# A change to a kernel

A Trainium2 kernel in raw Bass. Each change is traced through the code before it is run; then its result is given, and at the end why.

## The inputs

The reference program's inputs, by name, type and shape:

~~~text
L0_attn_X: float32 [4, 512, 512]
L0_attn_ln_w: float32 [512]
L0_attn_ln_b: float32 [512]
L0_attn_W_in: float32 [512, 1536]
L0_attn_W_out: float32 [512, 512]
L0_ffn_gate_w: float32 [512, 64]
L0_ffn_bias: float32 [64]
L0_ffn_w_gate: float32 [64, 512, 192]
L0_ffn_w_up: float32 [64, 512, 192]
L0_ffn_w_down: float32 [64, 192, 512]
L0_ffn_ws_gate: float32 [512, 192]
L0_ffn_ws_up: float32 [512, 192]
L0_ffn_ws_down: float32 [192, 512]
~~~

## The kernel

This version passes the check below.

~~~python
from contextlib import ExitStack
import concourse.bass as bass
import numpy as np
from concourse import mybir
F32 = mybir.dt.float32
F32R = mybir.dt.float32r
BF16 = mybir.dt.bfloat16
U32 = mybir.dt.uint32
ALU = mybir.AluOpType
ACT = mybir.ActivationFunctionType
AX = mybir.AxisListType.X
D = 512
T = 2048
NT = 16
B = 4
S = 512
NH = 16
DH = 32
E = 64
K = 6
F = 192
FH = 96
CAP = 96
NG = 8
KG = 4
ROW = D + E
EPS = 1e-5
BIG = 3.0e38
SM = float(1.0 / np.sqrt(np.float32(DH)))
C_ID, C_UT, C_LM, C_IE, C_RB, C_TK, C_N = 0, 128, 256, 320, 384, 448, 464
def shape_constants():
    c = np.zeros((128, C_N), np.float32)
    p = np.arange(128)
    c[:, C_ID:C_ID + 128] = np.eye(128)
    c[:, C_UT:C_UT + 128] = p[:, None] < np.arange(128)[None, :]
    g = np.arange(NG)
    c[:, C_LM:C_LM + 64] = (g[None, :] < g[:, None]).astype(np.float32).reshape(1, 64)
    c[:, C_IE:C_IE + 64] = np.arange(E)[None, :]
    c[:, C_RB:C_RB + 64] = E * CAP - CAP * np.arange(E)[None, :]
    c[:, C_TK:C_TK + 16] = T - (np.arange(NT)[None, :] * 128 + p[:, None])
    rot = DH // 2
    inv = (np.float32(1.0) / np.float32(10000.0) ** (np.arange(0, rot, 2, dtype=np.float32) / np.float32(rot))).astype(np.float32)
    ang = np.repeat((np.arange(S, dtype=np.float32)[:, None] * inv[None, :]).astype(np.float32), 2, axis=-1)
    r = np.zeros((DH, 2, S), np.float32)
    r[:, 0, :] = 1.0
    r[:rot, 0, :] = np.cos(ang).T
    r[:rot, 1, :] = np.sin(ang).T * np.where(np.arange(rot) % 2 == 0, -1.0, 1.0)[:, None]
    return c, np.tile(r, (4, 1, 1)).astype(np.float32)
class Queues:
    def __init__(self, nc, ctx):
        self.items = {n: [] for n in ("pe", "act", "dve", "pool", "sp")}
        self.sem = {n: ctx.enter_context(nc.semaphore("done_" + n)) for n in self.items}
        self.count = dict.fromkeys(self.items, 0)
        self.dma_count = {}
        self.dma_last = {}
    def op(self, eng, fn, *waits):
        self.count[eng] += 1
        self.items[eng].append((fn, waits, self.sem[eng], 1))
        return ("done_" + eng, self.sem[eng], self.count[eng])
    def quiet(self, eng, fn, *waits):
        self.items[eng].append((fn, waits, None, 0))
    def dma(self, eng, name, sem, fn, *waits):
        self.dma_count[name] = self.dma_count.get(name, 0) + 16
        self.items[eng].append((fn, waits, sem, 16))
        self.dma_last[name] = (name, sem, self.dma_count[name])
        return self.dma_last[name]
    def wait(self, eng, *waits):
        self.items[eng].append((None, waits, None, 0))
    def all_done(self):
        return [("done_" + n, self.sem[n], v) for n, v in self.count.items() if v] + list(self.dma_last.values())
    def emit(self, eng, e):
        seen = {}
        for fn, waits, sem, by in self.items[eng]:
            for w in waits:
                for name, s, v in (w if isinstance(w, list) else [w]):
                    if seen.get(name, 0) < v:
                        e.wait_ge(s, v)
                        seen[name] = v
            if fn is not None:
                ins = fn(e)
                if sem is not None:
                    ins.then_inc(sem, by)
def macaron_kernel(nc, X_in, ln_w, ln_b, W_in, W_out, gate_w, bias, w_gate, w_up, w_down,
                   ws_gate, ws_up, ws_down, consts, rope, out):
    x_rows = X_in.rearrange("b s d -> (b s) d")
    o_rows = out.rearrange("b s d -> (b s) d")
    with ExitStack() as ctx:
        base = 16 * 1024 + 128
        names = {}
        def at(name, off, shape, dt=F32):
            names[name] = names.get(name, 0) + 1
            return nc.alloc_sbuf_tensor_at(f"{name}_{names[name]}", shape, dt, offset=base + off)
        def sem(name):
            return ctx.enter_context(nc.semaphore(name))
        KB = 1024
        X = at("X", 0, [128, NT, D])
        cst = at("cst", 32 * KB, [128, C_N])
        utb = at("utb", 34 * KB, [128, 128], BF16)
        onb = at("onb", 34 * KB + 256, [128, 128], BF16)
        biasb = at("biasb", 34 * KB + 512, [128, E])
        lnw = at("lnw", 34 * KB + 768, [128, 4])
        lnb = at("lnb", 34 * KB + 800, [128, 4])
        gw = at("gw", 35 * KB, [128, 4, E])
        wsgu = at("wsgu", 36 * KB, [128, 4, 2, F])
        wsd = at("wsd", 42 * KB, [128, 2, D])
        A0 = 46 * KB
        ident = cst[:, C_ID:C_ID + 128]
        ps = [ctx.enter_context(nc.psum_tensor(f"ps{i}", [128, 2, 512], F32)) for i in range(4)]
        def bank(i):
            return ps[i // 2][:, i % 2, :]
        q = Queues(nc, ctx)
        op, dma = q.op, q.dma
        s_x = [sem(f"s_x{g}") for g in range(4)]
        s_c = sem("s_c")
        s_ln = sem("s_ln")
        s_fw = sem("s_fw")
        s_aw = sem("s_aw")
        tx = [dma("sp", f"x{g}", s_x[g], lambda e, g=g: e.dma_start(
            X[:, 4 * g:4 * g + 4, :], x_rows[512 * g:512 * g + 512, :].rearrange("(i p) d -> p i d", p=128)))
            for g in range(4)]
        tc = dma("act", "c", s_c, lambda e: e.dma_start(cst[:, :], consts))
        tc = dma("act", "c", s_c, lambda e: e.dma_start(biasb[:, :], bias.partition_broadcast(128)))
        tc = dma("act", "c", s_c, lambda e: e.dma_start(gw[:, :, :], gate_w.rearrange("(p c) n -> p c n", c=4)))
        tfw = dma("act", "fw", s_fw, lambda e: e.dma_start(wsgu[:, :, 0, :], ws_gate.rearrange("(p c) n -> p c n", c=4)))
        tfw = dma("act", "fw", s_fw, lambda e: e.dma_start(wsgu[:, :, 1, :], ws_up.rearrange("(p c) n -> p c n", c=4)))
        tfw = dma("act", "fw", s_fw, lambda e: e.dma_start(wsd[0:FH, :, :], ws_down.rearrange("(c p) n -> p c n", c=2)))
        tln = dma("act", "ln", s_ln, lambda e: e.dma_start(lnw[:, :], ln_w.rearrange("(p c) -> p c", c=4)))
        tln = dma("act", "ln", s_ln, lambda e: e.dma_start(lnb[:, :], ln_b.rearrange("(p c) -> p c", c=4)))
        op("dve", lambda e: e.tensor_copy(utb[:, :], cst[:, C_UT:C_UT + 128]), tc)
        tcb = op("dve", lambda e: e.memset(onb[:, :], 1.0))
        t_x = [tx[i // 4] for i in range(NT)]
        def rstd(src_var, ve, sq, r, t, wait):
            a = op("dve", lambda e: e.tensor_scalar(ve, src_var, EPS, None, ALU.add), wait)
            b = op("act", lambda e: e.activation(sq, ve, ACT.Sqrt), a)
            c = op("dve", lambda e: e.reciprocal(r, sq), b)
            c = op("dve", lambda e: e.tensor_tensor(t, r, r, ALU.mult), c)
            c = op("dve", lambda e: e.tensor_tensor(t, t, ve, ALU.mult), c)
            c = op("dve", lambda e: e.tensor_scalar(t, t, -0.5, 1.5, ALU.mult, ALU.add), c)
            return op("dve", lambda e: e.tensor_tensor(r, r, t, ALU.mult), c)
        def ffn(n, t_x):
            NR = 7
            ring = [(at("gu", A0 + r * 10 * KB, [128, 4, 2, F]), at("wd", A0 + r * 10 * KB + 6 * KB, [FH, 2, D]))
                    for r in range(NR)]
            A1 = A0 + 70 * KB
            xnT = at("xnT", A1, [128, 4, T])
            XN = at("XN", A1 + 32 * KB, [128, 4, D])
            buf = [at("buf", A1 + j * 2304, [CAP, ROW]) for j in range(4)]
            o = A1 + 4 * 2304
            bufT = [at("bufT", o + j * 1536, [128, 4, CAP]) for j in range(2)]
            sg = [at("sg", o + 3072 + j * 768, [FH, 2, CAP]) for j in range(2)]
            hT = [at("hT", o + 4608 + j * 768, [FH, 2, CAP]) for j in range(2)]
            osb = [at("osb", o + 6144 + j * 2048, [CAP, D]) for j in range(3)]
            A2 = A1 + 40 * KB
            R = [at(f"R{j}", A2 + 4 * KB * j, [128, NT, E]) for j in range(7)]
            G = [at("G", A2 + 12 * KB * j, [128, K, D]) for j in range(2)]
            SELb = at("SELb", A2 + 28 * KB, [128, NT, E], BF16)
            CUMb = at("CUMb", A2 + 30 * KB, [128, NT, E], BF16)
            keyT = at("keyT", A2 + 32 * KB, [128, T // 2])
            sgs = at("sgs", A2 + 36 * KB, [FH, 2, S])
            hTs = at("hTs", A2 + 40 * KB, [FH, 2, S])
            A3 = A2 + 44 * KB
            BS = at("BS", A3, [128, NT, 6])
            MV = at("MV", A3 + 384, [128, NT, 2])
            VE = at("VE", A3 + 512, [128, NT])
            SQ = at("SQ", A3 + 576, [128, NT])
            RS = at("RS", A3 + 640, [128, NT])
            TM = at("TM", A3 + 704, [128, NT])
            V8 = at("V8", A3 + 768, [128, NT, 8])
            I8 = at("I8", A3 + 1280, [128, NT, 8], U32)
            SLOT = at("SLOT", A3 + 1792, [128, NT, 8], U32)
            i6 = at("i6", A3 + 2304, [128, NT])
            den = at("den", A3 + 2368, [128, NT])
            lst = at("lst", A3 + 2432, [128, CAP])
            cand = at("cand", A3 + 2816, [E, 2 * CAP])
            first = at("first", A3 + 3584, [E, CAP])
            tok = at("tok", A3 + 3968, [CAP, E], U32)
            tokf = at("tokf", A3 + 4224, [CAP, E])
            assert A3 + 4480 <= 207 * KB
            xn_d = nc.dram_tensor(f"xn_d{n}", [T, ROW], F32, kind="Internal").ap()
            out_d = nc.dram_tensor(f"out_d{n}", [E * CAP, D], F32, kind="Internal").ap()
            s_ring = [sem(f"s_ring{n}_{r}") for r in range(NR)]
            s_xn = [sem(f"s_xn{n}_{r}") for r in range(4)]
            s_w = sem(f"s_w{n}")
            s_buf = [sem(f"s_buf{n}_{r}") for r in range(4)]
            s_out = [sem(f"s_out{n}_{r}") for r in range(3)]
            s_g = [sem(f"s_g{n}_{r}") for r in range(2)]
            def load(x, *waits):
                gu, wd = ring[x % NR]
                nm, s = f"ring{n}_{x % NR}", s_ring[x % NR]
                dma("sp", nm, s, lambda e: e.dma_start(gu[:, :, 0, :], w_gate[x].rearrange("(p c) f -> p c f", c=4)), *waits)
                dma("sp", nm, s, lambda e: e.dma_start(gu[:, :, 1, :], w_up[x].rearrange("(p c) f -> p c f", c=4)))
                return dma("sp", nm, s, lambda e: e.dma_start(wd[:, :, :], w_down[x].rearrange("(c p) h -> p c h", c=2)))
            t_ring = {x: load(x) for x in range(NR)}
            tb, t_evT, t_lg, t_xnd = {}, {}, {}, {}
            for g in range(4):
                tiles = range(4 * g, 4 * g + 4)
                for i in tiles:
                    tb[i] = op("dve", lambda e, i=i: e.bn_stats(BS[:, i, :], X[:, i, :]), t_x[i])
                for i in tiles:
                    tb[i] = op("dve", lambda e, i=i: e.bn_aggr(MV[:, i, :], BS[:, i, :]), tb[i])
                gs = slice(4 * g, 4 * g + 4)
                tr = rstd(MV[:, gs, 1], VE[:, gs], SQ[:, gs], RS[:, gs], TM[:, gs], tb[4 * g + 3])
                for i in tiles:
                    w = [t_evT[i - 4], t_xnd[i - 4]] if i >= 4 else []
                    tn = op("dve", lambda e, i=i: e.tensor_scalar(XN[:, i % 4, :], X[:, i, :], MV[:, i, 0:1], RS[:, i:i + 1],
                                                                  ALU.subtract, ALU.mult), tr, *w)
                    t_xnd[i] = dma("act", f"xn{n}_{i % 4}", s_xn[i % 4], lambda e, i=i: e.dma_start(
                        xn_d[128 * i:128 * i + 128, 0:D], XN[:, i % 4, :]), tn)
                    w = [t_evT[i - 2]] if i >= 2 else []
                    for c in range(4):
                        tt = op("pe", lambda e, i=i, c=c: e.transpose(bank(i % 2)[:, 128 * c:128 * c + 128], XN[:, i % 4, c:D:4], ident),
                                tn, tc, *w)
                    t_evT[i] = op("act", lambda e, i=i: e.copy(xnT[:, :, 128 * i:128 * i + 128],
                                                               bank(i % 2).rearrange("p (c t) -> p c t", c=4)), tt)
                    for c in range(4):
                        t_lg[i] = op("pe", lambda e, i=i, c=c: e.matmul(
                            bank(2 + i // 8)[:, 64 * (i % 8):64 * (i % 8) + 64],
                            xnT[:, c, 128 * i:128 * i + 128], gw[:, c, :], start=(c == 0), stop=(c == 3)), t_evT[i])
            t_hs, t_up, t_sh, t_dn, t_shc = {}, {}, {}, {}, {}
            def shared_up(gq):
                w = [t_hs[gq - 1]] if gq else []
                for j in range(4):
                    for c in range(4):
                        t_up[gq] = op("pe", lambda e, j=j, c=c: e.matmul(
                            bank(4 + j)[0:FH, :], wsgu[:, c, j // 2, FH * (j % 2):FH * (j % 2) + FH],
                            xnT[:, c, S * gq:S * gq + S], start=(c == 0), stop=(c == 3)), tfw, t_evT[4 * gq + 3], *w)
            def shared_act(gq):
                w = [t_hs[gq - 1]] if gq else []
                a = op("act", lambda e: e.activation(sgs[:, :, :], ps[2][0:FH, :, :], ACT.Silu), t_up[gq], *w)
                w = [t_dn[gq - 1]] if gq else []
                t_hs[gq] = op("dve", lambda e: e.tensor_tensor(hTs[:, :, :], sgs[:, :, :], ps[3][0:FH, :, :], ALU.mult), a, *w)
            def shared_down(gq):
                for j in range(4):
                    i = 4 * gq + j
                    w = [t_shc[i - 2]] if i >= 2 else [t_evT[NT - 1]]
                    for h in range(2):
                        t_dn[gq] = op("pe", lambda e, j=j, i=i, h=h: e.matmul(
                            bank(i % 2), hTs[:, h, 128 * j:128 * j + 128], wsd[0:FH, h, :],
                            start=(h == 0), stop=(h == 1)), t_hs[gq], *w)
                    w = [t_sh[i - 4]] if i >= 4 else [t_xnd[NT - 4 + i]]
                    t_shc[i] = op("act", lambda e, i=i: e.activation(XN[:, i % 4, :], bank(i % 2), ACT.Copy, scale=0.5), t_dn[gq], *w)
                    t_sh[i] = op("pool", lambda e, i=i: e.tensor_tensor(X[:, i, :], X[:, i, :], XN[:, i % 4, :], ALU.add), t_shc[i])
            SC, SB, P1, P2, SEL, W, P3 = [r[:, :, :] for r in R]
            flat = lambda ap: ap.rearrange("p i e -> p (i e)")
            grp = lambda ap: ap.rearrange("p i (g j) -> p (i g) j", j=8)
            bE = lambda ap: ap.unsqueeze(2).to_broadcast([128, NT, E])
            cE = lambda o: cst[:, o:o + 64].unsqueeze(1).to_broadcast([128, NT, E])
            dv = lambda fn, *w: op("dve", fn, *w)
            TT = lambda o, a, b, f: (lambda e: e.tensor_tensor(o, a, b, f))
            shared_up(0)
            t_sc = op("act", lambda e: e.activation(SC.rearrange("p (a i) e -> p a (i e)", a=2), ps[1][:, :, :], ACT.Sigmoid), t_lg[NT - 1])
            shared_act(0)
            shared_up(1)
            shared_down(0)
            t = dv(TT(SB, SC, biasb[:, :].unsqueeze(1).to_broadcast([128, NT, E]), ALU.add), t_sc, tc)
            s8 = grp(SB)
            part = lambda ap, o, m, j: flat(ap)[:, o:o + m * j].rearrange("p (m j) -> p m j", j=j)
            h1, l1 = part(P1, 0, 128, 4), part(P1, 512, 128, 4)
            h2, l2, u2 = part(P2, 0, 128, 2), part(P2, 256, 128, 2), part(P2, 512, 128, 2)
            h3, l3, u3, gsum, rank, msk, neg = (flat(P3)[:, 128 * j:128 * j + 128] for j in range(7))
            dv(TT(h1, s8[:, :, 0::2], s8[:, :, 1::2], ALU.max), t)
            t = dv(TT(l1, s8[:, :, 0::2], s8[:, :, 1::2], ALU.min), t)
            dv(TT(h2, h1[:, :, 0::2], h1[:, :, 1::2], ALU.max), t)
            dv(TT(l2, h1[:, :, 0::2], h1[:, :, 1::2], ALU.min), t)
            t = dv(TT(u2, l1[:, :, 0::2], l1[:, :, 1::2], ALU.max), t)
            t = dv(TT(l2, l2, u2, ALU.max), t)
            dv(TT(h3, h2[:, :, 0], h2[:, :, 1], ALU.max), t)
            dv(TT(l3, h2[:, :, 0], h2[:, :, 1], ALU.min), t)
            t = dv(TT(u3, l2[:, :, 0], l2[:, :, 1], ALU.max), t)
            t = dv(TT(l3, l3, u3, ALU.max), t)
            t = dv(TT(gsum, h3, l3, ALU.add), t)
            G3 = gsum.rearrange("p (i g) -> p i g", g=NG)
            ga = G3.unsqueeze(2).to_broadcast([128, NT, NG, NG])
            gb = G3.unsqueeze(3).to_broadcast([128, NT, NG, NG])
            r4 = lambda ap: ap.rearrange("p i (g j) -> p i g j", j=NG)
            dv(TT(r4(P1), ga, gb, ALU.is_gt), t)
            t = dv(TT(r4(P2), ga, gb, ALU.is_equal), t)
            t = dv(TT(P2, P2, cE(C_LM), ALU.mult), t)
            t = dv(TT(P1, P1, P2, ALU.add), t)
            t = dv(lambda e: e.tensor_reduce(rank, grp(P1), AX, ALU.add), t)
            t = dv(lambda e: e.tensor_scalar(msk, rank, float(KG), None, ALU.is_lt), t)
            t = dv(lambda e: e.tensor_scalar(neg, msk, BIG, -BIG, ALU.mult, ALU.add), t)
            bg = lambda ap: ap.unsqueeze(2).to_broadcast([128, 128, 8])
            t = dv(TT(grp(P1), s8, bg(msk), ALU.mult), t)
            t = dv(TT(grp(P1), grp(P1), bg(neg), ALU.add), t)
            shared_act(1)
            for i in range(NT):
                tv = dv(lambda e, i=i: e.max(V8[:, i, :], P1[:, i, :]), t)
            for i in range(NT):
                ti = dv(lambda e, i=i: e.max_index(I8[:, i, :], V8[:, i, :], P1[:, i, :]), tv)
            t = dv(lambda e: e.tensor_copy(i6[:, :], I8[:, :, K - 1]), ti)
            dv(TT(P2, cE(C_IE), bE(i6[:, :]), ALU.is_le), t)
            t = dv(TT(SEL, P1, bE(V8[:, :, K - 1]), ALU.is_equal), t)
            t3 = dv(TT(P3, P1, bE(V8[:, :, K - 1]), ALU.is_gt), t)
            t = dv(TT(P2, P2, SEL, ALU.mult), t)
            t_sel = dv(TT(SEL, P2, P3, ALU.add), t, t3)
            t_key = dv(TT(flat(P1).rearrange("p (i a e) -> p a i e", a=2, e=E), SEL.rearrange("p (a i) e -> p a i e", a=2),
                          cst[:, C_TK:C_TK + 16].rearrange("p (a i) -> p a i", a=2).unsqueeze(3).to_broadcast([128, 2, 8, E]),
                          ALU.mult), t_sel)
            for i in range(8):
                tp = op("pe", lambda e, i=i: e.transpose(bank(2 + i // 4)[:, 128 * (i % 4):128 * (i % 4) + 128],
                                                         flat(P1)[:, 128 * i:128 * i + 128], ident), t_key, t_sc)
            shared_up(2)
            shared_down(1)
            t = dv(TT(P2, SC, SEL, ALU.mult), t_sel)
            t = dv(lambda e: e.tensor_reduce(den[:, :], P2, AX, ALU.add), t)
            t = dv(lambda e: e.reciprocal(den[:, :], den[:, :]), t)
            t = dv(lambda e: e.scalar_tensor_tensor(out=W, in0=P2, scalar=1.25, in1=bE(den[:, :]), op0=ALU.mult, op1=ALU.mult), t)
            t_wd = dma("act", f"w{n}", s_w, lambda e: e.dma_start(xn_d[:, D:ROW].rearrange("(i p) e -> p i e", p=128), W), t)
            t_kT = dv(lambda e: e.tensor_copy(keyT[:, :].rearrange("p (a b) -> p a b", a=2), ps[1][:, :, :]), tp)
            shared_act(2)
            t = t_kT
            for r in range(CAP // 8):
                t = dv(lambda e, r=r: e.max(lst[:, 8 * r:8 * r + 8], keyT[:, :]), t)
                if r < CAP // 8 - 1:
                    t = dv(lambda e, r=r: e.match_replace(keyT[:, :], lst[:, 8 * r:8 * r + 8], keyT[:, :], 0.0), t)
                if r == 5:
                    shared_up(3)
                    shared_down(2)
                    shared_act(3)
            dv(lambda e: e.tensor_copy(cand[:, 0:CAP], lst[0:E, :]), t)
            t = dv(lambda e: e.tensor_copy(cand[:, CAP:2 * CAP], lst[E:128, :]), t)
            for r in range(CAP // 8):
                t = dv(lambda e, r=r: e.max(first[:, 8 * r:8 * r + 8], cand[:, :]), t)
                if r < CAP // 8 - 1:
                    t = dv(lambda e, r=r: e.match_replace(cand[:, :], first[:, 8 * r:8 * r + 8], cand[:, :], 0.0), t)
            tp = op("pe", lambda e: e.transpose(bank(2)[0:CAP, 0:E], first[:, :], cst[0:E, C_ID:C_ID + E]), t, t_kT)
            t = dv(lambda e: e.tensor_scalar(tokf[:, :], bank(2)[0:CAP, 0:E], -1.0, float(T), ALU.mult, ALU.add), tp)
            t_tok = dv(lambda e: e.tensor_scalar(tok[:, :], tokf[:, :], float(T - 1), None, ALU.min), t)
            shared_down(3)
            t_sb = dv(lambda e: e.tensor_copy(SELb[:, :, :], SEL), t_sel)
            t = dv(lambda e: e.memset(CUMb[:, 0, :], 0.0))
            for i in range(1, NT):
                t = dv(lambda e, i=i: e.tensor_tensor(CUMb[:, i, :], CUMb[:, i - 1, :], SELb[:, i - 1, :], ALU.add), t, t_sb)
            fb = lambda ap, h: ap[:, 8 * h:8 * h + 8, :].rearrange("p i e -> p (i e)")
            for h in range(2):
                op("pe", lambda e, h=h: e.matmul(bank(2 + h), utb[:, :], fb(SELb, h), start=True, stop=False), t, t_tok, tcb)
                tp = op("pe", lambda e, h=h: e.matmul(bank(2 + h), onb[:, :], fb(CUMb, h), start=False, stop=True), t)
            pos = ps[1][:, :, :].rearrange("p a (i e) -> p (a i) e", e=E)
            t = dv(TT(P1, cE(C_RB), pos, ALU.subtract), tp)
            t2 = dv(lambda e: e.scalar_tensor_tensor(out=flat(P2).rearrange("p (a n) -> p a n", a=2), in0=ps[1][:, :, :], scalar=float(CAP),
                                                     in1=flat(SEL).rearrange("p (a n) -> p a n", a=2), op0=ALU.is_lt, op1=ALU.mult), tp)
            t_pos = t2
            t = dv(TT(P1, P1, P2, ALU.mult), t2)
            for i in range(NT):
                tv = dv(lambda e, i=i: e.max(V8[:, i, :], P1[:, i, :]), t)
            t_slot = dv(lambda e: e.tensor_scalar(SLOT[:, :, :], V8[:, :, :], -1.0, float(E * CAP), ALU.mult, ALU.add), tv)
            t_buf, t_bT, t_gu, t_h, t_d, t_ev, t_out = {}, {}, {}, {}, {}, {}, {}
            def gather(x):
                w = [t_ev[x - 4]] if x >= 4 else [t_tok, t_wd, t_up[3]] + [t_xnd[i] for i in range(NT - 4, NT)]
                t_buf[x] = dma("pool", f"buf{n}_{x % 4}", s_buf[x % 4], lambda e: e.indirect_dma_start(
                    out=buf[x % 4][:, :], out_offset=None, in_=xn_d, in_offset=bass.IndirectOffsetOnAxis(ap=tok[:, x:x + 1], axis=0),
                    bounds_check=T - 1, oob_is_err=False), *w)
            for x in range(4):
                gather(x)
            for st in range(E + 2):
                x = st
                if x < E:
                    w = [t_bT[x - 2]] if x >= 2 else [t_shc[NT - 1]]
                    for c in range(4):
                        tt = op("pe", lambda e, x=x, c=c: e.transpose(bank(x % 2)[:, CAP * c:CAP * c + CAP],
                                                                      buf[x % 4][:, c:D:4], cst[0:CAP, C_ID:C_ID + CAP]), t_buf[x], *w)
                    w = [t_gu[x - 2]] if x >= 2 else []
                    t_bT[x] = op("act", lambda e, x=x: e.copy(bufT[x % 2][:, :, :], bank(x % 2)[:, 0:4 * CAP].rearrange("p (c t) -> p c t", c=4)), tt, *w)
                x = st - 1
                if 0 <= x < E:
                    gu, wd = ring[x % NR]
                    w = [t_h[x - 2]] if x >= 2 else [t_pos]
                    for j in range(4):
                        for c in range(4):
                            t_gu[x] = op("pe", lambda e, x=x, gu=gu, j=j, c=c: e.matmul(
                                bank(2 + x % 2)[0:FH, CAP * j:CAP * j + CAP], gu[:, c, j // 2, FH * (j % 2):FH * (j % 2) + FH],
                                bufT[x % 2][:, c, :], start=(c == 0), stop=(c == 3)), t_bT[x], t_ring[x], *w)
                    w = [t_h[x - 2]] if x >= 2 else []
                    a = op("act", lambda e, x=x: e.activation(sg[x % 2][:, :, :].rearrange("p a b -> p (a b)"),
                                                              bank(2 + x % 2)[0:FH, 0:2 * CAP], ACT.Silu), t_gu[x], *w)
                    w = [t_d[x - 2]] if x >= 2 else []
                    t_h[x] = op("dve", lambda e, x=x: e.tensor_tensor(
                        hT[x % 2][:, :, :].rearrange("p a b -> p (a b)"), sg[x % 2][:, :, :].rearrange("p a b -> p (a b)"),
                        bank(2 + x % 2)[0:FH, 2 * CAP:4 * CAP], ALU.mult), a, *w)
                x = st - 2
                if 0 <= x < E:
                    gu, wd = ring[x % NR]
                    w = [t_ev[x - 2]] if x >= 2 else [t_hs[3]]
                    for h in range(2):
                        t_d[x] = op("pe", lambda e, x=x, wd=wd, h=h: e.matmul(bank(4 + x % 2)[0:CAP, :], hT[x % 2][:, h, :], wd[:, h, :],
                                                                            start=(h == 0), stop=(h == 1)), t_h[x], *w)
                    w = [t_out[x - 3]] if x >= 3 else []
                    t_ev[x] = op("dve", lambda e, x=x: e.tensor_scalar(osb[x % 3][:, :], bank(4 + x % 2)[0:CAP, :],
                                                                       buf[x % 4][:, D + x:D + x + 1], None, ALU.mult), t_d[x], *w)
                    t_out[x] = dma("sp", f"out{n}_{x % 3}", s_out[x % 3], lambda e, x=x: e.dma_start(
                        out_d[CAP * x:CAP * x + CAP, :], osb[x % 3][:, :]), t_ev[x])
                    if x + NR < E:
                        t_ring[x + NR] = load(x + NR, t_d[x])
                    if x + 4 < E:
                        gather(x + 4)
            t_cx = {}
            for i in range(NT):
                g = G[i % 2]
                w = [t_cx[i - 2]] if i >= 2 else [t_slot]
                tm = op("dve", lambda e, g=g: e.memset(g[:, :, :], 0.0), *w)
                for k in range(K):
                    tg = dma("pool", f"g{n}_{i % 2}", s_g[i % 2], lambda e, g=g, i=i, k=k: e.indirect_dma_start(
                        out=g[:, k, :], out_offset=None, in_=out_d, in_offset=bass.IndirectOffsetOnAxis(ap=SLOT[:, i, k:k + 1], axis=0),
                        bounds_check=E * CAP - 1, oob_is_err=False), tm, *[t_out[x] for x in range(E - 3, E)])
                t = op("dve", lambda e, g=g: e.tensor_tensor(g[:, 0::2, :], g[:, 0::2, :], g[:, 1::2, :], ALU.add), tg)
                t = op("dve", lambda e, g=g: e.tensor_tensor(g[:, 0, :], g[:, 0, :], g[:, 2, :], ALU.add), t)
                t = op("dve", lambda e, g=g: e.tensor_tensor(g[:, 0, :], g[:, 0, :], g[:, 4, :], ALU.add), t)
                t_cx[i] = op("dve", lambda e, g=g, i=i: e.tensor_tensor(X[:, i, :], X[:, i, :], g[:, 0, :], ALU.add), t, t_sh[i])
            return [t_cx[i] for i in range(NT)]
        def phase():
            done = q.all_done()
            for n in q.items:
                q.wait(n, done)
        def attention(t_x):
            win = at("win", A0, [128, 4, 3 * D])
            wout = at("wout", A0 + 24 * KB, [128, 4, D])
            rp = at("rp", A0 + 32 * KB, [128, 2, S])
            xT = at("xT", A0 + 36 * KB, [128, 4, S])
            Z = at("Z", A0 + 44 * KB, [128, 2, D])
            ZH = at("ZH", A0 + 48 * KB, [128, 2, D])
            V = at("V", A0 + 52 * KB, [128, 4, NH, 64])
            HI = at("HI", A0 + 68 * KB, [128, 4, S], F32R)
            LO = at("LO", A0 + 76 * KB, [128, 4, S], F32R)
            Qs = at("Qs", A0 + 84 * KB, [98, 8, S], F32R)
            Ks = at("Ks", A0 + 100 * KB, [98, 8, S], F32R)
            PT = [at("PT", A0 + 116 * KB + 4 * KB * j, [128, 2, S]) for j in range(4)]
            cT = at("cT", A0 + 132 * KB, [128, 4, S])
            t1 = at("t1", A0 + 140 * KB, [128, 2, S])
            t2 = at("t2", A0 + 144 * KB, [128, 2, S])
            RD = at("RD", A0 + 148 * KB, [128, 2, S])
            Mx = at("Mx", A0 + 152 * KB, [128, 4, 8])
            mh = at("mh", A0 + 153 * KB, [8, 2, S], F32R)
            BS = at("BS", A0 + 157 * KB, [128, 4, 6])
            MV = at("MV", A0 + 157 * KB + 96, [128, 4, 2])
            sc4 = [at("sc4", A0 + 157 * KB + 128 + 32 * j, [128, 4]) for j in range(4)]
            s_st = sem("s_st")
            s_m = sem("s_m")
            taw = dma("sp", "aw", s_aw, lambda e: e.dma_start(win[:, :, :], W_in.rearrange("(p c) n -> p c n", c=4)))
            taw = dma("sp", "aw", s_aw, lambda e: e.dma_start(wout[:, :, :], W_out.rearrange("(c p) n -> p c n", c=4)))
            taw = dma("sp", "aw", s_aw, lambda e: e.dma_start(rp[:, :, :], rope))
            op("dve", lambda e: e.memset(V[:, :, :, 32:64], 1.0))
            t_one = op("dve", lambda e: e.memset(Ks[96:98, :, :].bitcast(F32), 1.0))
            mx = [None]
            st = {"ring01": [None, None], "xT": [], "V": [], "hilo": None, "stack": None, "t1": [None, None], "pt": [None] * 4,
                  "ctx": [None, None], "cT": [], "S": [None, None], "m": None, "Z": [None, None], "zh": [None, None], "mx": None}
            turn = [0]
            def take():
                j = turn[0] % 2
                turn[0] += 1
                return j, ([st["ring01"][j]] if st["ring01"][j] else [])
            w_ = lambda *xs: [x for x in xs if x]
            t_xo = {}
            def prepare(b):
                tb = {}
                VE, SQ, RS, TM = [a[:, :] for a in sc4]
                tr = None
                for j in range(4):
                    tb[j] = op("dve", lambda e, j=j: e.bn_stats(BS[:, j, :], X[:, 4 * b + j, :]), t_x[4 * b + j], *w_(st["mx"]))
                for j in range(4):
                    tb[j] = op("dve", lambda e, j=j: e.bn_aggr(MV[:, j, :], BS[:, j, :]), tb[j])
                tr = rstd(MV[:, :, 1], VE, SQ, RS, TM, tb[3])
                for j in range(4):
                    i = 4 * b + j
                    tz = op("dve", lambda e, i=i, j=j: e.tensor_scalar(Z[:, j % 2, :], X[:, i, :], MV[:, j, 0:1], RS[:, j:j + 1],
                                                                       ALU.subtract, ALU.mult), tr, *w_(st["Z"][j % 2]))
                    t_xo[i] = op("pool", lambda e, i=i, j=j: e.tensor_tensor(X[:, i, :], X[:, i, :], Z[:, j % 2, :], ALU.add), tz)
                    t = op("dve", lambda e, j=j: e.bn_stats(BS[:, j, :], Z[:, j % 2, :]), tz)
                    t = op("dve", lambda e, j=j: e.bn_aggr(MV[:, j, :], BS[:, j, :]), t)
                    t = rstd(MV[:, j:j + 1, 1], VE[:, j:j + 1], SQ[:, j:j + 1], RS[:, j:j + 1], TM[:, j:j + 1], t)
                    th = op("dve", lambda e, j=j: e.tensor_scalar(ZH[:, j % 2, :], Z[:, j % 2, :], MV[:, j, 0:1], RS[:, j:j + 1],
                                                                  ALU.subtract, ALU.mult), t, *w_(st["zh"][j % 2]))
                    st["mx"] = th
                    st["Z"][j % 2] = [th, t_xo[i]]
                    bk, w = take()
                    for c in range(4):
                        tt = op("pe", lambda e, j=j, c=c, bk=bk: e.transpose(bank(bk)[:, 128 * c:128 * c + 128], ZH[:, j % 2, c:D:4], ident), th, *w)
                    st["zh"][j % 2] = tt
                    for c in range(4):
                        te = op("act", lambda e, j=j, c=c, bk=bk: e.activation(
                            xT[:, c, 128 * j:128 * j + 128], bank(bk)[:, 128 * c:128 * c + 128], ACT.Identity,
                            bias=lnb[:, c:c + 1], scale=lnw[:, c:c + 1]), tt, tln, *st["xT"])
                    st["ring01"][bk] = te
                st["xTr"] = te
                rd = []
                for j in range(4):
                    bk, w = take()
                    for c in range(4):
                        tt = op("pe", lambda e, j=j, c=c, bk=bk: e.matmul(bank(bk), xT[:, c, 128 * j:128 * j + 128], win[:, c, 2 * D:3 * D],
                                                                          start=(c == 0), stop=(c == 3)), te, taw, *w)
                    tv = op("act", lambda e, j=j, bk=bk: e.copy(V[:, j, :, 0:32], bank(bk).rearrange("p (h d) -> p h d", d=DH)), tt, *st["V"])
                    st["ring01"][bk] = tv
                st["Vr"] = tv
            def project(b, hf):
                for ch in range(4):
                    col = D * (ch // 2) + 256 * hf + 128 * (ch % 2)
                    bk, w = take()
                    for c in range(4):
                        tp = op("pe", lambda e, c=c, bk=bk, col=col: e.matmul(bank(bk), win[:, c, col:col + 128], xT[:, c, :],
                                                                            start=(c == 0), stop=(c == 3)), st["xTr"], taw, *w)
                    y = ch % 2
                    w = w_(st["t1"][y])
                    a = op("dve", lambda e, bk=bk, y=y: e.stream_shuffle(t2[:, y, :], bank(bk), [i ^ 1 for i in range(32)]), tp, *w)
                    a = op("pool", lambda e, y=y: e.tensor_tensor(t2[:, y, :], t2[:, y, :], rp[:, 1, :], ALU.mult), a, taw)
                    d = op("dve", lambda e, bk=bk, y=y: e.tensor_tensor(t1[:, y, :], bank(bk), rp[:, 0, :], ALU.mult), tp, taw, *w)
                    st["ring01"][bk] = d
                    d = op("pool", lambda e, y=y: e.tensor_tensor(t1[:, y, :], t1[:, y, :], t2[:, y, :], ALU.add), d, a)
                    h = op("act", lambda e, y=y, ch=ch: e.copy(HI[:, ch, :], t1[:, y, :]), d, *w_(st["stack"]))
                    l = op("dve", lambda e, y=y, ch=ch: e.tensor_tensor(LO[:, ch, :], t1[:, y, :], HI[:, ch, :].bitcast(F32), ALU.subtract),
                           h, *w_(st["stack"]))
                    st["t1"][y] = l
                if hf == 1:
                    st["xT"] = [tp]
                st["hilo"] = l
            def stack():
                for dst, ch, parts in ((Qs, 0, (HI, HI, LO)), (Ks, 2, (HI, LO, HI))):
                    for s_, src in enumerate(parts):
                        for j in range(4):
                            t = dma("sp", "st", s_st, lambda e, dst=dst, ch=ch, s_=s_, src=src, j=j: e.dma_start(
                                dst[32 * s_:32 * s_ + 32, j::4, :].bitcast(F32), src[32 * j:32 * j + 32, ch:ch + 2, :].bitcast(F32)), st["hilo"], *w_(*st["S"]))
                st["stack"] = t
            def maxima():
                tm = {}
                for hl in range(8):
                    for p2 in range(2):
                        bk = 1 + (2 * hl + p2) % 2
                        for y in range(2):
                            qt = 2 * p2 + y
                            t = op("pe", lambda e, bk=bk, y=y, hl=hl, qt=qt: e.matmul(
                                ps[bk][:, y, :], Qs[0:96, hl, 128 * qt:128 * qt + 128], Ks[0:96, hl, :], start=True, stop=True),
                                st["stack"], *w_(st["S"][bk - 1]))
                        st["S"][bk - 1] = op("dve", lambda e, bk=bk, hl=hl, p2=p2: e.tensor_reduce(
                            Mx[:, 2 * p2:2 * p2 + 2, hl], ps[bk][:, :, :], AX, ALU.max, negate=True), t, *w_(st["m"]))
                return st["S"][1]
            def rows(tm):
                bk, w = take()
                for qt in range(4):
                    t = op("pe", lambda e, qt=qt, bk=bk: e.transpose(bank(bk)[0:8, 128 * qt:128 * qt + 128], Mx[:, qt, :], ident), tm, *w)
                st["m"] = t
                a = op("act", lambda e, bk=bk: e.copy(mh[:, 0, :], bank(bk)[0:8, :]), t, *w_(st.get("md")))
                d = op("dve", lambda e, bk=bk: e.tensor_tensor(mh[:, 1, :], bank(bk)[0:8, :], mh[:, 0, :].bitcast(F32), ALU.subtract), a)
                st["ring01"][bk] = d
                for j in range(2):
                    st["md"] = dma("act", "m", s_m, lambda e, j=j: e.dma_start(Qs[96 + j:97 + j, :, :].bitcast(F32), mh[:, j, :].bitcast(F32)), d)
            def heads(b, hf):
                for pr in range(4):
                    ck = pr % 2
                    cb = bank(6 + ck)
                    for p2 in range(2):
                        for hh in range(2):
                            hl = 2 * pr + hh
                            bk = 1 + hh
                            for y in range(2):
                                kt = 2 * p2 + y
                                t = op("pe", lambda e, bk=bk, y=y, hl=hl, kt=kt: e.matmul(
                                    ps[bk][:, y, :], Ks[0:98, hl, 128 * kt:128 * kt + 128], Qs[0:98, hl, :], start=True, stop=True),
                                    st["stack"], st["md"], t_one, *w_(st["S"][bk - 1]))
                            z = 2 * p2 + hh
                            st["S"][bk - 1] = op("act", lambda e, bk=bk, z=z: e.activation(
                                PT[z][:, :, :], ps[bk][:, :, :], ACT.Exp, scale=SM), t, *w_(st["pt"][z]))
                    for kt in range(4):
                        for hh in range(2):
                            z = 2 * (kt // 2) + hh
                            h = 8 * hf + 2 * pr + hh
                            t = op("pe", lambda e, kt=kt, hh=hh, z=z, h=h, cb=cb: e.matmul(
                                cb[64 * hh:64 * hh + 64, :], V[:, kt, h, :], PT[z][:, kt % 2, :],
                                start=(kt == 0), stop=(kt == 3), skip_group_check=True),
                                st["S"][0], st["S"][1], st["Vr"], *(st["ctx"][ck] or []))
                    for z in range(4):
                        st["pt"][z] = t
                    r = op("dve", lambda e, ck=ck, cb=cb: e.reciprocal(RD[:, ck, :], cb), t)
                    done = []
                    for hh in range(2):
                        h = 8 * hf + 2 * pr + hh
                        done.append(op("dve", lambda e, ck=ck, cb=cb, hh=hh, h=h: e.tensor_tensor(
                            cT[32 * (h % 4):32 * (h % 4) + 32, h // 4, :], cb[64 * hh:64 * hh + 32, :],
                            RD[64 * hh + 32:64 * hh + 64, ck, :], ALU.mult), r, *st["cT"]))
                    st["ctx"][ck] = done
                if hf == 1:
                    st["V"] = [t]
                    st["cT"] = []
                st["cTr"] = done
            def result(b):
                for j in range(4):
                    i = 4 * b + j
                    bk, w = take()
                    for c in range(4):
                        t = op("pe", lambda e, j=j, c=c, bk=bk: e.matmul(bank(bk), cT[:, c, 128 * j:128 * j + 128], wout[:, c, :],
                                                                        start=(c == 0), stop=(c == 3)), *st["cTr"], taw, *w)
                    t_xo[i] = op("dve", lambda e, i=i, bk=bk: e.tensor_tensor(X[:, i, :], X[:, i, :], bank(bk), ALU.add), t, t_xo[i])
                    st["ring01"][bk] = t_xo[i]
                st["cT"] = [t]
            steps = [(b, hf) for b in range(B) for hf in range(2)]
            prepare(0)
            project(0, 0)
            stack()
            for n, (b, hf) in enumerate(steps):
                tm = maxima()
                rows(tm)
                if n + 1 < len(steps):
                    nb, nh = steps[n + 1]
                    if nh == 1:
                        project(nb, 1)
                heads(b, hf)
                if n + 1 < len(steps):
                    nb, nh = steps[n + 1]
                    if nh == 0:
                        prepare(nb)
                        project(nb, 0)
                    stack()
                if hf == 1:
                    result(b)
            return [t_xo[i] for i in range(NT)]
        t_x = ffn(0, t_x)
        phase()
        t_x = attention(t_x)
        phase()
        t_x = ffn(1, t_x)
        s_o = sem("s_o")
        for i in range(NT):
            to = dma("sp", "o", s_o, lambda e, i=i: e.dma_start(o_rows[128 * i:128 * i + 128, :], X[:, i, :]), t_x[i])
        q.wait("sp", to)
        block = ctx.enter_context(nc.Block())
        block.sync(lambda e: q.emit("sp", e))
        block.scalar(lambda e: q.emit("act", e))
        block.vector(lambda e: q.emit("dve", e))
        block.gpsimd(lambda e: q.emit("pool", e))
        block.tensor(lambda e: q.emit("pe", e))
_INS = ["L0_attn_X", "L0_attn_ln_w", "L0_attn_ln_b", "L0_attn_W_in", "L0_attn_W_out", "L0_ffn_gate_w", "L0_ffn_bias",
        "L0_ffn_w_gate", "L0_ffn_w_up", "L0_ffn_w_down", "L0_ffn_ws_gate", "L0_ffn_ws_up", "L0_ffn_ws_down"]
def kernel(**inputs):
    import concourse.bacc as bacc
    from concourse.bass_utils import run_bass_kernel_spmd
    nc = bacc.Bacc("TRN2", target_bir_lowering=False, num_devices=1)
    given = {n: np.ascontiguousarray(inputs[n]) for n in _INS}
    given["consts"], given["rope"] = shape_constants()
    arrays, args = {}, []
    for n, a in given.items():
        arrays["in_" + n] = a
        args.append(nc.dram_tensor("in_" + n, a.shape, mybir.dt.from_np(a.dtype), kind="ExternalInput").ap())
    args.append(nc.dram_tensor("out_0", (B, S, D), F32, kind="ExternalOutput").ap())
    macaron_kernel(nc, *args)
    r = run_bass_kernel_spmd(nc, [arrays], core_ids=[0])
    return r.results[0]["out_0"]
~~~

## The check

Each version is built for the chip and then run in the instruction-level simulator with its race detector on. The run must end, and the outputs must be finite and agree with the reference within bounds. A version can fail by a data race, a semaphore race, a deadlock, NaN or inf, wrong values, a read of memory that it has not written, or a refusal by the build. The simulator fills memory that was never written with NaN and refuses most reads of bytes that still belong to an earlier tile.

## Change 1, to the kernel above

~~~diff
--- before.py
+++ after.py
@@ -36,7 +36,6 @@
     g = np.arange(NG)
     c[:, C_LM:C_LM + 64] = (g[None, :] < g[:, None]).astype(np.float32).reshape(1, 64)
     c[:, C_IE:C_IE + 64] = np.arange(E)[None, :]
-    c[:, C_RB:C_RB + 64] = E * CAP - CAP * np.arange(E)[None, :]
     c[:, C_TK:C_TK + 16] = T - (np.arange(NT)[None, :] * 128 + p[:, None])
     rot = DH // 2
     inv = (np.float32(1.0) / np.float32(10000.0) ** (np.arange(0, rot, 2, dtype=np.float32) / np.float32(rot))).astype(np.float32)
@@ -137,7 +136,7 @@
             c = op("dve", lambda e: e.tensor_tensor(t, t, ve, ALU.mult), c)
             c = op("dve", lambda e: e.tensor_scalar(t, t, -0.5, 1.5, ALU.mult, ALU.add), c)
             return op("dve", lambda e: e.tensor_tensor(r, r, t, ALU.mult), c)
-        def ffn(n, t_x):
+        def ffn(n, t_x, y):
             NR = 7
             ring = [(at("gu", A0 + r * 10 * KB, [128, 4, 2, F]), at("wd", A0 + r * 10 * KB + 6 * KB, [FH, 2, D]))
                     for r in range(NR)]
@@ -152,9 +151,6 @@
             osb = [at("osb", o + 6144 + j * 2048, [CAP, D]) for j in range(3)]
             A2 = A1 + 40 * KB
             R = [at(f"R{j}", A2 + 4 * KB * j, [128, NT, E]) for j in range(7)]
-            G = [at("G", A2 + 12 * KB * j, [128, K, D]) for j in range(2)]
-            SELb = at("SELb", A2 + 28 * KB, [128, NT, E], BF16)
-            CUMb = at("CUMb", A2 + 30 * KB, [128, NT, E], BF16)
             keyT = at("keyT", A2 + 32 * KB, [128, T // 2])
             sgs = at("sgs", A2 + 36 * KB, [FH, 2, S])
             hTs = at("hTs", A2 + 40 * KB, [FH, 2, S])
@@ -167,7 +163,6 @@
             TM = at("TM", A3 + 704, [128, NT])
             V8 = at("V8", A3 + 768, [128, NT, 8])
             I8 = at("I8", A3 + 1280, [128, NT, 8], U32)
-            SLOT = at("SLOT", A3 + 1792, [128, NT, 8], U32)
             i6 = at("i6", A3 + 2304, [128, NT])
             den = at("den", A3 + 2368, [128, NT])
             lst = at("lst", A3 + 2432, [128, CAP])
@@ -177,13 +172,12 @@
             tokf = at("tokf", A3 + 4224, [CAP, E])
             assert A3 + 4480 <= 207 * KB
             xn_d = nc.dram_tensor(f"xn_d{n}", [T, ROW], F32, kind="Internal").ap()
-            out_d = nc.dram_tensor(f"out_d{n}", [E * CAP, D], F32, kind="Internal").ap()
             s_ring = [sem(f"s_ring{n}_{r}") for r in range(NR)]
             s_xn = [sem(f"s_xn{n}_{r}") for r in range(4)]
             s_w = sem(f"s_w{n}")
             s_buf = [sem(f"s_buf{n}_{r}") for r in range(4)]
-            s_out = [sem(f"s_out{n}_{r}") for r in range(3)]
-            s_g = [sem(f"s_g{n}_{r}") for r in range(2)]
+            s_out = sem(f"s_out{n}")
+            s_y = sem(f"s_y{n}")
             def load(x, *waits):
                 gu, wd = ring[x % NR]
                 nm, s = f"ring{n}_{x % NR}", s_ring[x % NR]
@@ -216,7 +210,7 @@
                         t_lg[i] = op("pe", lambda e, i=i, c=c: e.matmul(
                             bank(2 + i // 8)[:, 64 * (i % 8):64 * (i % 8) + 64],
                             xnT[:, c, 128 * i:128 * i + 128], gw[:, c, :], start=(c == 0), stop=(c == 3)), t_evT[i])
-            t_hs, t_up, t_sh, t_dn, t_shc = {}, {}, {}, {}, {}
+            t_hs, t_up, t_sh, t_dn, t_shc, w_out = {}, {}, {}, {}, {}, []
             def shared_up(gq):
                 w = [t_hs[gq - 1]] if gq else []
                 for j in range(4):
@@ -240,6 +234,7 @@
                     w = [t_sh[i - 4]] if i >= 4 else [t_xnd[NT - 4 + i]]
                     t_shc[i] = op("act", lambda e, i=i: e.activation(XN[:, i % 4, :], bank(i % 2), ACT.Copy, scale=0.5), t_dn[gq], *w)
                     t_sh[i] = op("pool", lambda e, i=i: e.tensor_tensor(X[:, i, :], X[:, i, :], XN[:, i % 4, :], ALU.add), t_shc[i])
+                    w_out.append(dma("act", f"y{n}", s_y, lambda e, i=i: e.dma_start(y[128 * i:128 * i + 128, :], X[:, i, :]), t_sh[i]))
             SC, SB, P1, P2, SEL, W, P3 = [r[:, :, :] for r in R]
             flat = lambda ap: ap.rearrange("p i e -> p (i e)")
             grp = lambda ap: ap.rearrange("p i (g j) -> p (i g) j", j=8)
@@ -294,9 +289,9 @@
             t3 = dv(TT(P3, P1, bE(V8[:, :, K - 1]), ALU.is_gt), t)
             t = dv(TT(P2, P2, SEL, ALU.mult), t)
             t_sel = dv(TT(SEL, P2, P3, ALU.add), t, t3)
-            t_key = dv(TT(flat(P1).rearrange("p (i a e) -> p a i e", a=2, e=E), SEL.rearrange("p (a i) e -> p a i e", a=2),
-                          cst[:, C_TK:C_TK + 16].rearrange("p (a i) -> p a i", a=2).unsqueeze(3).to_broadcast([128, 2, 8, E]),
-                          ALU.mult), t_sel)
+            t_key = dv(lambda e: e.scalar_tensor_tensor(
+                out=P1, in0=SEL, scalar=float(T), in1=cst[:, C_TK:C_TK + 16].unsqueeze(2).to_broadcast([128, NT, E]),
+                op0=ALU.mult, op1=ALU.add), t_sel)
             for i in range(8):
                 tp = op("pe", lambda e, i=i: e.transpose(bank(2 + i // 4)[:, 128 * (i % 4):128 * (i % 4) + 128],
                                                          flat(P1)[:, 128 * i:128 * i + 128], ident), t_key, t_sc)
@@ -325,32 +320,16 @@
                 if r < CAP // 8 - 1:
                     t = dv(lambda e, r=r: e.match_replace(cand[:, :], first[:, 8 * r:8 * r + 8], cand[:, :], 0.0), t)
             tp = op("pe", lambda e: e.transpose(bank(2)[0:CAP, 0:E], first[:, :], cst[0:E, C_ID:C_ID + E]), t, t_kT)
-            t = dv(lambda e: e.tensor_scalar(tokf[:, :], bank(2)[0:CAP, 0:E], -1.0, float(T), ALU.mult, ALU.add), tp)
-            t_tok = dv(lambda e: e.tensor_scalar(tok[:, :], tokf[:, :], float(T - 1), None, ALU.min), t)
+            t = dv(lambda e: e.tensor_scalar(tokf[:, :], bank(2)[0:CAP, 0:E], float(T), float(T), ALU.is_gt, ALU.mult), tp)
+            t_tok = dv(lambda e: e.scalar_tensor_tensor(out=tok[:, :], in0=tokf[:, :], scalar=float(T), in1=bank(2)[0:CAP, 0:E],
+                                                        op0=ALU.add, op1=ALU.subtract), t)
             shared_down(3)
-            t_sb = dv(lambda e: e.tensor_copy(SELb[:, :, :], SEL), t_sel)
-            t = dv(lambda e: e.memset(CUMb[:, 0, :], 0.0))
-            for i in range(1, NT):
-                t = dv(lambda e, i=i: e.tensor_tensor(CUMb[:, i, :], CUMb[:, i - 1, :], SELb[:, i - 1, :], ALU.add), t, t_sb)
-            fb = lambda ap, h: ap[:, 8 * h:8 * h + 8, :].rearrange("p i e -> p (i e)")
-            for h in range(2):
-                op("pe", lambda e, h=h: e.matmul(bank(2 + h), utb[:, :], fb(SELb, h), start=True, stop=False), t, t_tok, tcb)
-                tp = op("pe", lambda e, h=h: e.matmul(bank(2 + h), onb[:, :], fb(CUMb, h), start=False, stop=True), t)
-            pos = ps[1][:, :, :].rearrange("p a (i e) -> p (a i) e", e=E)
-            t = dv(TT(P1, cE(C_RB), pos, ALU.subtract), tp)
-            t2 = dv(lambda e: e.scalar_tensor_tensor(out=flat(P2).rearrange("p (a n) -> p a n", a=2), in0=ps[1][:, :, :], scalar=float(CAP),
-                                                     in1=flat(SEL).rearrange("p (a n) -> p a n", a=2), op0=ALU.is_lt, op1=ALU.mult), tp)
-            t_pos = t2
-            t = dv(TT(P1, P1, P2, ALU.mult), t2)
-            for i in range(NT):
-                tv = dv(lambda e, i=i: e.max(V8[:, i, :], P1[:, i, :]), t)
-            t_slot = dv(lambda e: e.tensor_scalar(SLOT[:, :, :], V8[:, :, :], -1.0, float(E * CAP), ALU.mult, ALU.add), tv)
             t_buf, t_bT, t_gu, t_h, t_d, t_ev, t_out = {}, {}, {}, {}, {}, {}, {}
             def gather(x):
                 w = [t_ev[x - 4]] if x >= 4 else [t_tok, t_wd, t_up[3]] + [t_xnd[i] for i in range(NT - 4, NT)]
                 t_buf[x] = dma("pool", f"buf{n}_{x % 4}", s_buf[x % 4], lambda e: e.indirect_dma_start(
                     out=buf[x % 4][:, :], out_offset=None, in_=xn_d, in_offset=bass.IndirectOffsetOnAxis(ap=tok[:, x:x + 1], axis=0),
-                    bounds_check=T - 1, oob_is_err=False), *w)
+                    bounds_check=T - 1, oob_is_err=True), *w)
             for x in range(4):
                 gather(x)
             for st in range(E + 2):
@@ -365,7 +344,7 @@
                 x = st - 1
                 if 0 <= x < E:
                     gu, wd = ring[x % NR]
-                    w = [t_h[x - 2]] if x >= 2 else [t_pos]
+                    w = [t_h[x - 2]] if x >= 2 else []
                     for j in range(4):
                         for c in range(4):
                             t_gu[x] = op("pe", lambda e, x=x, gu=gu, j=j, c=c: e.matmul(
@@ -388,26 +367,14 @@
                     w = [t_out[x - 3]] if x >= 3 else []
                     t_ev[x] = op("dve", lambda e, x=x: e.tensor_scalar(osb[x % 3][:, :], bank(4 + x % 2)[0:CAP, :],
                                                                        buf[x % 4][:, D + x:D + x + 1], None, ALU.mult), t_d[x], *w)
-                    t_out[x] = dma("sp", f"out{n}_{x % 3}", s_out[x % 3], lambda e, x=x: e.dma_start(
-                        out_d[CAP * x:CAP * x + CAP, :], osb[x % 3][:, :]), t_ev[x])
+                    t_out[x] = dma("pool", f"out{n}", s_out, lambda e, x=x: e.indirect_dma_start(
+                        out=y, out_offset=bass.IndirectOffsetOnAxis(ap=tok[:, x:x + 1], axis=0), in_=osb[x % 3][:, :], in_offset=None,
+                        bounds_check=T - 1, oob_is_err=True, compute_op=ALU.add), t_ev[x], *(w_out[-1:] if x == 0 else [t_out[x - 1]]))
                     if x + NR < E:
                         t_ring[x + NR] = load(x + NR, t_d[x])
                     if x + 4 < E:
                         gather(x + 4)
-            t_cx = {}
-            for i in range(NT):
-                g = G[i % 2]
-                w = [t_cx[i - 2]] if i >= 2 else [t_slot]
-                tm = op("dve", lambda e, g=g: e.memset(g[:, :, :], 0.0), *w)
-                for k in range(K):
-                    tg = dma("pool", f"g{n}_{i % 2}", s_g[i % 2], lambda e, g=g, i=i, k=k: e.indirect_dma_start(
-                        out=g[:, k, :], out_offset=None, in_=out_d, in_offset=bass.IndirectOffsetOnAxis(ap=SLOT[:, i, k:k + 1], axis=0),
-                        bounds_check=E * CAP - 1, oob_is_err=False), tm, *[t_out[x] for x in range(E - 3, E)])
-                t = op("dve", lambda e, g=g: e.tensor_tensor(g[:, 0::2, :], g[:, 0::2, :], g[:, 1::2, :], ALU.add), tg)
-                t = op("dve", lambda e, g=g: e.tensor_tensor(g[:, 0, :], g[:, 0, :], g[:, 2, :], ALU.add), t)
-                t = op("dve", lambda e, g=g: e.tensor_tensor(g[:, 0, :], g[:, 0, :], g[:, 4, :], ALU.add), t)
-                t_cx[i] = op("dve", lambda e, g=g, i=i: e.tensor_tensor(X[:, i, :], X[:, i, :], g[:, 0, :], ALU.add), t, t_sh[i])
-            return [t_cx[i] for i in range(NT)]
+            return t_out[E - 1]
         def phase():
             done = q.all_done()
             for n in q.items:
@@ -611,15 +578,16 @@
                 if hf == 1:
                     result(b)
             return [t_xo[i] for i in range(NT)]
-        t_x = ffn(0, t_x)
+        y_d = nc.dram_tensor("y_d", [T, D], F32, kind="Internal").ap()
+        t_y = ffn(0, t_x, y_d)
         phase()
-        t_x = attention(t_x)
+        s_y = [sem(f"s_yx{g}") for g in range(4)]
+        t_x = [dma("sp", f"yx{g}", s_y[g], lambda e, g=g: e.dma_start(
+            X[:, 4 * g:4 * g + 4, :], y_d[512 * g:512 * g + 512, :].rearrange("(i p) d -> p i d", p=128)), t_y) for g in range(4)]
+        t_x = attention([t_x[i // 4] for i in range(NT)])
         phase()
-        t_x = ffn(1, t_x)
-        s_o = sem("s_o")
-        for i in range(NT):
-            to = dma("sp", "o", s_o, lambda e, i=i: e.dma_start(o_rows[128 * i:128 * i + 128, :], X[:, i, :]), t_x[i])
-        q.wait("sp", to)
+        t_y = ffn(1, t_x, o_rows)
+        q.wait("pool", t_y)
         block = ctx.enter_context(nc.Block())
         block.sync(lambda e: q.emit("sp", e))
         block.scalar(lambda e: q.emit("act", e))
~~~

### Trace

1. The hunks, in order.
   - `C_RB` is no longer filled; those 64 columns of `c` stay zero.
   - `ffn` gains a parameter `y`.
   - `G`, `SELb`, `CUMb`, `SLOT` and `out_d` go.
   - `s_out` becomes one semaphore, `s_y` is new, and `s_g` goes.
   - `shared_down` adds a DMA on act from X tile i to rows 128i.. of `y`, collected in `w_out`.
   - `t_key` writes P1 in its own order with a new key formula.
   - `tokf` and `tok` are computed differently from bank 2.
   - The position matmuls in banks 2 and 3, `t_pos` and `t_slot` are removed.
   - Gather has `oob_is_err=True`.
   - `t_gu` for x<2 loses its wait on `t_pos`.
   - `t_out` becomes an accumulating scatter on pool into `y`.
   - The combine loop goes.
   - Between phases X is reloaded from `y_d`; the second ffn targets `o_rows` and pool does the final wait.

2. Names left behind. `cE(C_RB)` was read only in the removed block, and `utb`, `onb` and `tcb` only in the removed matmuls. No remaining line reads `G`, `SLOT`, `t_slot`, `t_pos` or `t_cx`. In `ffn`, `y` is not rebound; the `y` loop variables belong to `attention`. Nothing dangles.

3. Keys. `t_key` is SEL*2048 + (2048 - t). A selected token has 4096 - t, from 2049 to 4096; an unselected one has 2048 - t, from 1 to 2048. All are exact in fp32 and distinct per expert. in0 is [128,16,64]; in1 is 16 columns unsqueezed and broadcast to [128,16,64], both in SBUF. It waits on `t_sel`, which follows the earlier P1 readers on dve through the chain `t`, `t3`.

4. Does the new layout still meet the split into `lst[0:E]` and `lst[E:128]`? Transpose block i takes columns 128i..128i+127, which are tiles 2i and 2i+1. Row e of `keyT` thus holds the even tiles for expert e, and row 64+e the odd tiles. Formerly the halves were tiles 0–7 and 8–15. `cand` merges both, and the global top 96 lies within the two top-96 lists for any split. `match_replace` writes 0.0, below every key, so no cleared entry returns: each half has 1024 positive keys and only 96 are drawn.

5. Indices. `tokf` is (key > 2048)*2048. `tok` is tokf + 2048 - key. For selected t: 4096 - (4096 - t) = t. For unselected t: 2048 - (2048 - t) = t. At the edges, t=2047 selected has key 2049, giving 2047; t=0 unselected has key 2048, not greater, giving 0. All 96 indices of a column are therefore distinct and within 0..2047, so the error flag on bounds never fires. The `tok` op has one PSUM input and one SBUF input, and writes U32 in SBUF. It waits on `tokf`.

6. Do spare slots add garbage? A spare slot names an unselected token. Its gathered weight is column D+x of `xn_d`, from W = P2*1.25/den with P2 = SC*SEL = 0. The osb row is 0 times a finite result, so the add changes nothing. With over 96 selected, descending keys keep the lowest token numbers, which is what the old exclusive position test `ALU.is_lt` CAP kept. The set and the weights match the old kernel; only summation order differs.

7. Duplicates. The Trainium skill's DMA page says a repeated destination index in one accumulating scatter loses additions. Step 5 gives unique indices within each DMA. Across experts the same token recurs, so successive scatters overlap in `y`. The same page warns that another accumulate's or a plain DMA's write that lands between the accumulate's read and write is lost, and that only the completion semaphore orders DMAs. The line `*(w_out[-1:] if x == 0 else [t_out[x - 1]])` makes scatter x wait for value 16x of `s_out`: scatter 1 waits 16, scatter 32 waits 512, scatter 63 waits 1008. Each is the full total of everything issued so far, so none overlaps.

8. First scatter against the initial rows. Sixteen act DMAs add 16 each to `s_y`; the last token is 256. Reaching 256 requires all sixteen complete, although they may finish in any order. When x=0 runs, `shared_down(3)` has been recorded, so `w_out[-1]` is tile 15. Later scatters inherit this through the chain. Every row of `y` is written before being read by the adds.

9. The act DMA source. It waits on `t_sh[i]`, the pool add into X tile i. Nothing in the same ffn writes that tile afterwards. In the first ffn, X is overwritten by the `yx` loads after `phase()`, whose `all_done` includes the last `y0` token and the last `out0` token on every queue. Those loads also name `t_y`. Hence they neither overrun the act reads nor read `y_d` early.

10. One shared `s_out` is also waited on by dve: `t_ev[x]` waits 16(x-2) before refilling osb[x%3]. For x=3 that is 16. Could scatter 1 supply part of that count? It is issued only after pool sees 16, so no. At x=32 the value 480 means scatters 0..29 are done; scatter 29 used slot 29%3=2, as does 32. Correct slot.

11. Removed `t_pos` wait. Bank 2 is last read by `tokf` and `t_tok`; `t_gu[0]` rewrites it. It waits on `t_bT[0]`, whose transposes wait on `t_buf[0]`, and gather 0 is issued after `t_tok`. Bank 3 was last read by `t_kT`, which PE awaited before transposing `first`. The x≥2 trips keep `t_h[x-2]`.

12. Queue cycles. Pool holds the sixteen X adds, gathers 0–3, out0, gather 4, out1, gather 5, up to out59, gather 63, then out60–63. out0 needs `t_ev[0]`, which depends on gather 0 only. At x=30, out30 needs `t_ev[30]`, which needs gather 30 (queued after out26) and out27; all precede it. Sp ring loads wait on `t_d`. On act, each y DMA waits on a pool add whose own need is the preceding act copy, already issued. Expert act copies come after all sixteen. No loop appears.

13. Buffers. buf, bufT and osb still overlie xnT up to 21504 bytes; gather 0–3 wait on `t_up[3]`, and osb and bufT are written downstream of it. buf[x%4] is refilled after `t_ev[x]`, its last reader. `tok` is rewritten only after `phase()`. No space is added on chip.

14. Attention receives tokens for X quarters; `bn_stats` waits on them, and the pool and result updates follow it. Ffn 1 uses `o_rows`, written fully before its adds, and pool waits for 1024 on `out1`.

15. Legality. Accumulation is issued from pool, as the skill's SWDGE rule demands, with fp32 to fp32. The exact signature of `compute_op` on an indirect start is not in the printed lines.

16. Weighing. No fault was followed to a failure. The riskiest access is the overlapping read-modify-write of `y` by 64 scatters; the wait on `t_out[x - 1]`, together with `w_out[-1:]` and the unique indices, closes it. The remaining doubt is builder acceptance of the indirect accumulate. The expected result is a pass.

Verdict before the run: it passes the check (chance of passing: 87 in 100).

### Result

The version passed the check.

## Why change 1 passed

A near version produced NaN or inf:

~~~text
NonfiniteError: y_d has 196608 nan elements, 75%
~~~

From that version to this one:

~~~diff
--- before.py
+++ after.py
@@ -235,5 +235,5 @@
                     t_shc[i] = op("act", lambda e, i=i: e.activation(XN[:, i % 4, :], bank(i % 2), ACT.Copy, scale=0.5), t_dn[gq], *w)
                     t_sh[i] = op("pool", lambda e, i=i: e.tensor_tensor(X[:, i, :], X[:, i, :], XN[:, i % 4, :], ALU.add), t_shc[i])
-                w_out.append(dma("act", f"y{n}", s_y, lambda e, i=i: e.dma_start(y[128 * i:128 * i + 128, :], X[:, i, :]), t_sh[i]))
+                    w_out.append(dma("act", f"y{n}", s_y, lambda e, i=i: e.dma_start(y[128 * i:128 * i + 128, :], X[:, i, :]), t_sh[i]))
             SC, SB, P1, P2, SEL, W, P3 = [r[:, :, :] for r in R]
             flat = lambda ap: ap.rearrange("p i e -> p (i e)")
~~~

The accumulating scatters into `y` need every row to hold its base value before the first add, because `compute_op=ALU.add` adds to what is already there. That rule comes from the code, together with the check that never-written memory holds NaN.

The `w_out.append(dma(...))` line inside `for j in range(4)` of `shared_down` supplies the base. Four calls with four tiles each issue sixteen writes and cover all 2048 rows. `w_out[-1:]` then makes the first scatter wait for the full count of 256, and `t_out[x - 1]` orders the rest.

The near version has that line one level out, after the `j` loop. It runs once per call with `i = 4 * gq + 3`, so only tiles 3, 7, 11 and 15 reach `y`. The other twelve tiles keep NaN, and adding to NaN leaves NaN.

The message fits. 196608 is 3 × 128 × 512, and 75% of 262144 is the same number; 262144 is 512 × 512, one quarter of `y_d`. The read named is therefore likely a `yx` load of one quarter, with three of its four tiles unwritten. The wait on `w_out[-1:]` still held there: it orders the writes that exist but cannot supply the missing ones.

The trace in hindsight. The forecast was right. Step 8 decided it: sixteen DMAs, a last token of 256, and every row of `y` written before the adds. That is the property the near version loses, with four writes and 64. Step 16 ranked the overlapping scatters as riskiest; steps 7 and 8 close both that order and the base coverage. One clause of step 12 is false: `t_ev[0]` does not depend on gather 0 only. PE runs its queue in order, and the transposes of experts 1 and 2, which wait on gathers 1 and 2, stand before `t_d[0]`. Those gathers are also queued on pool ahead of out0, so the step's conclusion of no cycle holds. 

Step 15 rested on an unseen signature for `compute_op` on an indirect start. The result settles that the build accepts it and that the simulator's values agree within bounds. The scatter order on a chip is not run; it rests on the completion waits of step 7.

To carry over. When a combine is replaced by accumulating scatters into DRAM, count the base writes against all destination rows, loop level included, and check that the first add waits for their full total; a correct wait does not show that every row was written.
